# A change to a kernel

A Trainium2 kernel in raw Bass for eight cores. Each change is traced through the code before it is run; then its result is given, and at the end why.

## The inputs

From the reference program:

~~~python
kernel_name = 'mk_flamingo_gated_d1_seqx_r4_ea8c8d'
~~~

The reference program's inputs, by name, type and shape, before any split over the cores:

~~~text
x: float32 [8, 256, 1024]
ctx_4096: float32 [8, 256, 1024]
g_xattn: float32 [1]
g_ffn: float32 [1]
L0_ffn_rmsnorm_weight: float32 [1024]
L0_ffn_Wg: float32 [2752, 1024]
L0_ffn_Wu: float32 [2752, 1024]
L0_ffn_Wd: float32 [1024, 2752]
~~~

## The kernel

This version passes the check below. Parts that the changes do not touch are left out, as marked.

~~~python
import math
from contextlib import ExitStack
import concourse.bass as bass
from concourse import mybir
from concourse.alu_op_type import AluOpType as ALU
F32 = mybir.dt.float32
BF16 = mybir.dt.bfloat16
F16 = mybir.dt.float16
ACT = mybir.ActivationFunctionType
AX_X = mybir.AxisListType.X
CORES = 8
P = 128
B, L, D, I = 8, 2 * P, 1024, 2752
HALF = D // 2
HEADS = HALF // P
NT = L // P
NK = D // P
NI = -(-I // P)
LAST = I - (NI - 1) * P
# ... lines 20 to 24 left out
TAKEN = -3.0e38
LN_EPS = 1e-5
RMS_EPS = 1e-6
# ... lines 28 to 34 stand in the diff
ROW_PAIRS = 8
GS_SLOTS = 3
WORK_BANKS = 4
# ... lines 38 to 41 left out
C_INV = 6 * P
C_AGG = C_INV + 4 * P
C_SUM = C_AGG + 4 * P
C_IDENT = C_SUM + P
C_END = C_IDENT + P
def dft_constants():
# ... lines 48 to 50 left out
    for eo in range(2):
# ... lines 52 to 58 left out
        u[P - 1] += m[P:].sum(axis=0)
# ... lines 60 to 73 left out
        for kind, (m, a) in enumerate(((inv_plain, inv_plain), (inv_corr, inv_agg))):
# ... lines 75 to 87 left out
    return [(a, min(a + NK, NI)) for a in range(0, NI, NK)]
Q_AFTER = 9
RMS_LOAD = 9
# ... lines 91 to 106 stand in the diff
        TRANSPOSED += [("q", t) for t in range(NT)]
    for _t in range(NT):
        if _u == H_AFTER[_t]:
            TRANSPOSED += [("h%d" % _t, n) for n in range(len(HIDDEN_TILES))]
    TRANSPOSED += [(_u, n) for n in range(len(tiles_of(_u)))]
# ... lines 112 to 128 stand in the diff
def work_use(*name):
    at = WORK.index(name)
    return at % WORK_BANKS, sum(WORK[n] is not None for n in range(at % WORK_BANKS, at, WORK_BANKS))
def transposed_before(u, n):
    return TRANSPOSED.index((u, n))
def split(u):
    return I if u < UNITS - 1 else LAST_SPLIT
def rounded_before(u):
    return 2 * u if u < NI else 2 * NI - 1 + u - NI
def products_before(n):
    return n + sum(1 for _, p in STEPS[:n] if p == PAIRS - 1)
def program(nc, io, out):
    ctx = ExitStack()
    with ctx:
# ... lines 143 to 147 left out
        xl = sb("xl", [P, NT, D])
        raw = sb("raw", [P, WD_SLOTS * I])
# ... lines 150 to 152 left out
        ws = sb("ws", [P, 32, 2])
        rw = sb("rw", [P, UNITS, 2])
        gs_2 = sb("gs_2", [P, 4 * P])
        hmax = sb("hmax", [P, NT, len(GROUPS)])
# ... lines 157 to 159 left out
        bn = sb("bn", [P, 2, NT, 2, 6])
# ... lines 161 to 167 left out
        veps, rstd, nmr, veps2, rstd2, rr2, ms, ms2, r2, a, amx, smax, s, rs, sc = col[:15]
        hm, s_127, s2, rs2, s2g, sc2 = col[15:21]
        mv = cols[:, 48:52].rearrange("p (t k) -> p t k", t=NT)
        mv2 = cols[:, 52:56].rearrange("p (t k) -> p t k", t=NT)
        REGION = 24 * D + P // 2
        region = sb("region", [P, REGION])
        taken = [0]
        def part(n):
            taken[0] += n
            assert taken[0] <= REGION
            return region[:, taken[0] - n:taken[0]]
# ... lines 179 to 184 left out
        ck = part(2 * D).rearrange("p (t d) -> p t d", t=NT)
        KS = [quarters(part(2 * D)) for _ in range(2)]
        US = [quarters(part(2 * D)) for _ in range(2)]
        PT, S1_0 = (quarters(part(2 * D)) for _ in range(2))
        folds = part(2 * D)
        qf, kf = halves(folds[:, 0:D]), halves(folds[:, D:2 * D])
        S1, WS = [S1_0, PT], [halves(part(D)), halves(folds[:, 0:D])]
        qn = halves(part(D))
        CR = heads(part(D))
        R_room = part(D)
        R = heads(R_room)
        w_rms = ck[:, 0, :]
        W = heads(part(D))
        WT = halves(part(D))
        ODD = heads(part(HALF))
        taken[0] = 0
        hid = part(NT * I).rearrange("p (t i) -> p t i", t=NT)
# ... lines 202 to 212 stand in the diff
        work = ctx.enter_context(nc.psum_tensor("work", [P, WORK_BANKS, 512], F32))
        slots = ctx.enter_context(nc.psum_tensor("slots", [P, T_SLOTS, NK, P], F16))
# ... lines 215 to 220 left out
        k_swapped = sem("k_swapped")
        u_swapped = [sem(f"u_swapped{h}") for h in range(2)]
        x_in = [[sem(f"x_in{t}_{c}") for c in range(2)] for t in range(NT)]
        ctx_in = [sem(f"ctx_in{h}") for h in range(2)]
        fold_done = [sem(f"fold_done{h}") for h in range(2)]
        gu_in = [sem(f"gu_in{n}") for n in range(GU_SLOTS)]
        wd_in = [sem(f"wd_in{n}") for n in range(WD_RING)]
# ... lines 228 to 234 left out
        row_scale_done = sem("row_scale_done")
# ... lines 236 to 258 left out
        weighted_done = sem("weighted_done")
        held_prod_done = sem("held_prod_done")
# ... lines 261 to 290 left out
        ident = const[:, C_IDENT:C_END]
        def table(first, j):
            return const[:, first + j * P:first + (j + 1) * P]
# ... lines 294 to 301 stand in the diff
            at = (WD_SLOTS - j % WD_RING) * I
# ... lines 303 to 318 stand in the diff
            return work[:, b, :]
        def freed(*name):
            return bank_free[work_use(*name)[0]]
        def wait_emptied(eng, *name):
            b, n = work_use(*name)
            eng.wait_ge(bank_free[b], n + 1)
        def down_tiles(j):
            if j < 4:
                return wdT_0[:, :, j * P:(j + 1) * P]
            to = wdT_1 if j < 6 else wdT_2
            return to[:, :, j % 2 * P:(j % 2 + 1) * P]
        def hidden_columns(p):
            return 2 * p * P, min(2 * (p + 1) * P, I)
        x_d = io["x"].rearrange("(t p) d -> p t d", p=P)
        c_d = io["ctx"].rearrange("(t p) d -> p t d", p=P)
        wd_d = io["wd"].rearrange("(j p) i -> j p i", p=P)
        out_d = out.rearrange("(t p) d -> p t d", p=P)
        block = ctx.enter_context(nc.Block())
        @block.sync
        def _(sp):
# ... lines 339 to 356 stand in the diff
                last = ck[P - 1:P, 1, h * HALF:(h + 1) * HALF]
                for dst, src in ((US[h][64:P, 1], US[h][0:64, 0]), (US[h][1:64, 1], US[h][65:P, 0]),
                                 (US[h][0:1, 1, 1], US[h][64:65, 0, 1]),
                                 (US[h][0:1, 1, 0], last)):
                    sp.dma_start(dst, src).then_inc(u_swapped[h], 16)
            for h in range(2):
                c = slice(h * HALF, (h + 1) * HALF)
                sp.dma_start(ck[:, :, c], c_d[:, :, c]).then_inc(ctx_in[h], 16)
                if h == 0:
                    sp.dma_start(const[:, 0:C_FWDS], io["const"][:, 0:C_FWDS]).then_inc(fwd_in, 16)
                    for t in range(NT):
                        for half in range(2):
                            d = slice(half * HALF, (half + 1) * HALF)
                            sp.dma_start(xl[:, t, d], x_d[:, t, d]).then_inc(x_in[t][half], 16)
                    sp.dma_start(const[:, C_FWDS:C_FWDU], io["const"][:, C_FWDS:C_FWDU]).then_inc(fwds_in, 16)
                    load(0)
                    load(1)
                    for first, end in ((C_IDENT, C_END), (C_FWDU, C_AGG)):
                        sp.dma_start(const[:, first:end], io["const"][:, first:end]).then_inc(const_in, 16)
# ... lines 376 to 386 stand in the diff
            sp.dma_start(w_rms, io["w_rms"].partition_broadcast(P)).then_inc(rms_in, 16)
            for u in [*range(RMS_LOAD, DOWN_LOAD), NI, *range(DOWN_LOAD, NI), *range(NI + 1, UNITS)]:
                load(u)
            for n, (_, t, first, c) in enumerate(FINALS):
                last = n == len(FINALS) - 1
                sp.wait_ge(added_by_dve if last else added_by_pool, 1 if last else n + 1)
                sp.dma_start(out_d[:, t, first:first + c], xl[:, t, first:first + c]).then_inc(result_out, 16)
            sp.wait_ge(result_out, 16 * len(FINALS))
        @block.gpsimd
        def _(pool):
            done = [0]
            def weights(end):
                for u in range(done[0], end):
                    pool.wait_ge(row_inverse_done, u + 1)
                    if u < NI:
                        for g in range(2 if u < NI - 1 else 1):
                            pool.tensor_scalar(raw_gu(u)[:, g, :], raw_gu(u)[:, g, :], rw[:, u, g:g + 1], LOW_MAGIC,
                                               ALU.mult, ALU.add).then_inc(rounded_by_pool, 1)
                    else:
                        t = raw_wd(u - NI)[:, 0:split(u)]
                        pool.tensor_scalar(t, t, rw[:, u, 0:1], LOW_MAGIC, ALU.mult, ALU.add).then_inc(rounded_by_pool, 1)
                done[0] = max(end, done[0])
            def fold_second():
                c = slice(HALF, D)
                pool.wait_ge(ctx_in[1], 16)
                for dst, src, reader in ((kf, ck[:, :, c], "ks"), (qf, qn, "q")):
                    if reader == "q":
                        pool.wait_ge(queries_done, 4)
                    full(pool, reader, 0, 1)
                    pool.tensor_tensor(dst[:, 0, :], src[:, 0, :], src[:, 1, :], ALU.add).then_inc(fold_done[1], 1)
                    pool.tensor_tensor(dst[:, 1, :], src[:, 0, :], src[:, 1, :], ALU.subtract).then_inc(fold_done[1], 1)
            def key_products(h):
                for i in range(2):
# ... lines 420 to 429 stand in the diff
            pool.wait_ge(var_done, 1)
            pool.tensor_tensor(rstd, veps, minus_half[:, :], ALU.pow).then_inc(rstd_done, 1)
            weights(1)
# ... lines 433 to 442 stand in the diff
                pool.tensor_tensor(rstd2[:, t:t + 1], veps2[:, t:t + 1], minus_half[:, 0:1], ALU.pow).then_inc(rstd2_done, 1)
                pool.wait_ge(mean_sq_eps_done, t + 1)
                pool.tensor_tensor(r2[:, t:t + 1], ms2[:, t:t + 1], minus_half[:, 0:1], ALU.pow).then_inc(rms_root_done, 1)
            def multiply(n):
# ... lines 447 to 449 left out
                if p < PAIRS - 1:
                    v = gs[n % GS_SLOTS].rearrange("p (u g c) -> p u g c", u=2, g=2)
                    pool.tensor_tensor(hid[:, t, c0:c1].rearrange("p (u c) -> p u c", u=2), v[:, :, 0, :], v[:, :, 1, :],
                                       ALU.mult).then_inc(hidden_done, 1)
                else:
                    v = gs[n % GS_SLOTS]
                    pool.tensor_tensor(hid[:, t, c0:c0 + P], v[:, 0:P], v[:, P:2 * P], ALU.mult).then_inc(hidden_done, 1)
                    pool.tensor_tensor(hid[:, t, c0 + P:c1], v[:, 2 * P:2 * P + LAST], v[:, 2 * P + LAST:3 * P],
                                       ALU.mult).then_inc(hidden_done, 1)
            weights(Q_AFTER + 1)
            for n in range(len(STEPS)):
                multiply(n)
                weights(MAXED[n])
# ... lines 463 to 467 left out
            weights(UNITS - 2)
            add(0)
            weights(UNITS)
# ... lines 471 to 473 left out
        def _(act):
            done = [0]
            def empty_slot(at, out_ap, src):
                act.wait_ge(slot_full, at + 1)
                act.activation(out_ap, src, ACT.Copy, bias=-HALF_MAGIC).then_inc(slot_free, 1)
            def weights(end):
                for u in range(done[0], end):
                    if WT_SLOTS <= u < NI:
                        full(act, "gu", step_of(1, (u - WT_SLOTS) // 2))
                    j = u - NI
                    if j >= 6:
                        full(act, "gu", step_of(1, 5))
                    for n, (b0, b1) in enumerate(tiles_of(u)):
                        at = transposed_before(u, n)
                        dst = wT[:, u % WT_SLOTS, n] if u < NI else down_tiles(j)[:, b0:b1, :]
                        empty_slot(at, dst, slots[:, at % T_SLOTS, 0:b1 - b0, :])
                done[0] = max(end, done[0])
            def spread_scales(p):
# ... lines 492 to 498 stand in the diff
                act.activation(dst[:, 0:c], full(act, "sc", p)[:, 0:c], ACT.Copy).then_inc(freed("sc", p), 1)
            def normalise_second():
                act.wait_ge(fold_done[0], 4)
                for t in range(NT):
                    act.activation(qn[:, t, :], xl[:, t, HALF:D], ACT.Identity,
                                   bias=nmr[:, t:t + 1], scale=rstd[:, t:t + 1]).then_inc(queries_done, 1)
            def empty(out_ap, *name):
                act.activation(out_ap, full(act, *name), ACT.Copy).then_inc(freed(*name), 1)
            def keys(h):
                for i in range(2):
                    empty(KS[h][:, 0, i, :], "k", h, i)
# ... lines 510 to 515 stand in the diff
            def odd(h):
                if h == 1:
                    act.wait_ge(corr_done, 2)
                act.activation(ODD[:, :, :], heads(full(act, "corr", h, 1)), ACT.Copy).then_inc(freed("corr", h, 1), 1)
            def exponents(h):
                act.wait_ge(nmax_done, h + 1)
                if h == 1:
                    full(act, "wt", 0, 1)
# ... lines 524 to 529 left out
            def weight_spectra(h, step):
                if step == 0:
                    if h == 1:
                        full(act, "wf", 0, 3)
                    for i in range(2):
                        empty(WT[:, i, :], "wt", h, i)
                else:
                    for i in range(2):
                        empty(WS[h][:, i, :], "wf", h, i)
# ... lines 539 to 541 left out
            act.activation(ident16[:, :], ident, ACT.Copy).then_inc(ident_done, 1)
            act.wait_ge(gate_in, 32)
            act.activation(tanhs[:, :], gates[:, :], ACT.Tanh).then_inc(gate_done, 1)
# ... lines 545 to 556 stand in the diff
            weights(5)
            exponents(1)
            normalise_weights(1)
# ... lines 560 to 570 stand in the diff
                t, p = STEPS[n]
                wait_emptied(act, "gu", n)
                if p < PAIRS - 1:
                    v = gs[n % GS_SLOTS].rearrange("p (u g c) -> p u g c", u=2, g=2)[:, :, 0, :]
                    act.activation(v, v, ACT.Silu, scale=s[:, t:t + 1]).then_inc(silu_done, 1)
                else:
                    for v in (gs[n % GS_SLOTS][:, 0:P], gs[n % GS_SLOTS][:, 2 * P:2 * P + LAST]):
                        act.activation(v, v, ACT.Silu, scale=s[:, t:t + 1]).then_inc(silu_done, 1)
            def hidden_tiles(t):
# ... lines 580 to 587 stand in the diff
            hidden_tiles(0)
            weights(H_AFTER[1])
            spread_scales(PAIRS)
            hidden_tiles(1)
            weights(UNITS)
            spread_scales(PAIRS + 1)
        @block.vector
        def _(dve):
            done = [0]
            def link(ins, s_, n):
                ins.then_inc(s_, 1)
# ... lines 599 to 605 stand in the diff
                    dve.wait_ge(wd_in[j % WD_RING], 16 * (j // WD_RING + 1))
                    src = raw_wd(j)
                n = 2 if u < NI - 1 else 1
                dve.tensor_reduce(am[:, u, 0:n], src, AX_X, ALU.max, apply_absolute_value=True).then_inc(row_max_done, 1)
            def row_scales(u, end):
                n = 2 if u < NI - 1 else 1
                dve.wait_ge(row_max_done, end)
                dve.tensor_scalar(ws[:, u:end, 0:n], am[:, u:end, 0:n], 1.0 / QMAX, 1e-8, ALU.mult,
                                  ALU.max).then_inc(row_scale_done, end - u)
            def inverse_scales(u, end):
                n = 2 if u < NI - 1 else 1
                dve.wait_ge(row_scale_done, end)
                dve.reciprocal(rw[:, u:end, 0:n], ws[:, u:end, 0:n]).then_inc(row_inverse_done, end - u)
            def weights(end):
                for u in range(done[0], end):
                    largest_rows(u)
                    row_scales(u, u + 1)
                    inverse_scales(u, u + 1)
                done[0] = max(end, done[0])
            def fold(dst, src, n):
                dve.tensor_tensor(dst[:, n, :], src[:, 0, :], src[:, 1, :],
                                  (ALU.add, ALU.subtract)[n]).then_inc(fold_done[0], 1)
            def products(h):
                if h == 1:
                    full(dve, "corr", 0, 0)
                for i in range(2):
                    full(dve, "q", h, i)
                b = work_use("q", h, 0)[0]
                queries = work[:, b:b + 2, :]
                for n in range(2):
                    if (n, h) == (1, 1):
                        dve.wait_ge(k_swapped, 32)
# ... lines 638 to 640 left out
                    dve.tensor_tensor(PT[:, n], queries, KS[h][:, n], ALU.mult).then_inc(products_done, 1)
# ... lines 642 to 644 left out
            def correlations(h):
                even = heads(full(dve, "corr", h, 0))
                wait_emptied(dve, "corr", h, 1)
                if h == 1:
                    dve.wait_ge(exp_done, HEADS)
                dve.tensor_tensor(CR[:, :, 0:P], even, ODD[:, :, :], ALU.add).then_inc(corr_done, 1)
# ... lines 651 to 657 stand in the diff
                    dve.max(M1[:, n, :], CR[:, n, :]).then_inc(top8_done, 1)
                for n in range(HEADS):
                    dve.wait_ge(top8_done, HEADS * h + n + 1)
# ... lines 661 to 666 stand in the diff
                dve.wait_ge(top16_done, HEADS * (h + 1))
                link(dve.memset(M2[:, :, TOPK - 8:8], TAKEN), pad_done, h + 1)
                for n in range(HEADS):
                    dve.match_replace(R[:, n, :], M2[:, n, :], R[:, n, :], TAKEN).then_inc(taken16_done, 1)
            def keep(h):
                for n in range(HEADS):
                    dve.wait_ge(taken16_done, HEADS * h + n + 1)
                    dve.wait_ge(exp_done, HEADS * h + n + 1)
                    dve.scalar_tensor_tensor(out=W[:, n, :], in0=R[:, n, :], scalar=-1.0e38, in1=W[:, n, :],
                                             op0=ALU.is_lt, op1=ALU.mult, accum_out=Z[:, n:n + 1]).then_inc(mask_done, 1)
# ... lines 677 to 680 left out
            def weighted(h):
                dve.wait_ge(u_swapped[h], 64)
                for i in (2, 3):
                    full(dve, "wf", h, i)
                b = work_use("wf", h, 2)[0]
                spectrum = work[:, b:b + 2, :]
                for k in range(2):
                    dve.tensor_tensor(S1[h][:, k], US[h][:, k], spectrum, ALU.mult).then_inc(weighted_done, 1)
# ... lines 689 to 694 stand in the diff
                dve.scalar_tensor_tensor(out=xl[:, t, c], in0=full(dve, "agg", h, t), scalar=tanhs[:, 0:1],
                                         in1=xl[:, t, c], op0=ALU.mult, op1=ALU.add).then_inc(x1_done, 1)
                dve.wait_ge(x1_done, 2 * h + t + 1)
                dve.sem_inc(freed("agg", h, t), 1)
                dve.bn_stats(bn[:, 1, t, h, :], xl[:, t, c]).then_inc(stats2_done, 1)
# ... lines 700 to 702 left out
            for t in range(NT):
# ... lines 704 to 707 left out
            for t in range(NT):
# ... lines 709 to 712 left out
            dve.scalar_tensor_tensor(out=nmr, in0=mv[:, :, 0], scalar=-1.0, in1=rstd,
                                     op0=ALU.mult, op1=ALU.mult).then_inc(shift_done, 1)
            dve.wait_ge(shift_done, 1)
            for t in range(NT):
                dve.tensor_scalar(qn[:, t, :], xl[:, t, 0:HALF], rstd[:, t:t + 1], nmr[:, t:t + 1], ALU.mult,
# ... lines 718 to 721 left out
            dve.wait_ge(set_up, 2)
            weights(1)
# ... lines 724 to 742 stand in the diff
                dve.bn_aggr(mv2[:, t, :], bn[:, 1, t, :, :]).then_inc(mean2_done, 1)
                dve.wait_ge(mean2_done, t + 1)
                dve.tensor_scalar(veps2[:, t:t + 1], mv2[:, t, 1:2], LN_EPS, None, ALU.add).then_inc(var2_done, 1)
                dve.scalar_tensor_tensor(out=U[:, t, :], in0=xl[:, t, :], scalar=mv2[:, t, 0:1], in1=w_rms,
                                         op0=ALU.subtract, op1=ALU.mult).then_inc(centred_done, 1)
# ... lines 748 to 751 left out
            def mean_square(t):
                dve.wait_ge(rstd2_done, t + 1)
                link(dve.tensor_tensor(one(rr2, t), one(rstd2, t), one(rstd2, t), ALU.mult), rstd2_sq_done, t + 1)
                link(dve.tensor_tensor(one(ms, t), one(rr2, t), mv2[:, t, 1:2], ALU.mult), mean_sq_done, t + 1)
                dve.tensor_scalar(one(ms2, t), one(ms, t), RMS_EPS, None, ALU.add).then_inc(mean_sq_eps_done, 1)
            def token_scales(t):
                dve.wait_ge(rms_root_done, t + 1)
                link(dve.tensor_tensor(one(a, t), one(rstd2, t), one(r2, t), ALU.mult), norm_scale_done, t + 1)
                dve.wait_ge(token_max_done, t + 1)
                link(dve.tensor_tensor(one(smax, t), one(amx, t), one(a, t), ALU.mult), scaled_max_done, t + 1)
                link(dve.tensor_scalar(one(s, t), one(smax, t), 1.0 / QMAX, 1e-8, ALU.mult, ALU.max), token_scale_done, t + 1)
                link(dve.reciprocal(one(rs, t), one(s, t)), token_inverse_done, t + 1)
                dve.tensor_tensor(one(sc, t), one(a, t), one(rs, t), ALU.mult).then_inc(round_scale_done, 1)
                dve.tensor_scalar(one(s_127, t), one(s, t), 1.0 / QMAX, None, ALU.mult).then_inc(scale_127_done, 1)
            dve.wait_ge(rms_in, 16)
            residual(1, 0)
            normalised(0)
            mean_square(0)
            residual(1, 1)
# ... lines 771 to 773 left out
            weights(Q_AFTER + 1)
            token_scales(1)
            def gate(n):
                p = STEPS[n][1]
                bank = full(dve, "gu", n)
                wait_emptied(dve, "sc", p)
# ... lines 780 to 786 stand in the diff
                for n in range(groups[0], end):
                    t, p = STEPS[n]
                    for g, (p0, p1) in enumerate(GROUPS):
# ... lines 790 to 795 left out
            def rounded(t):
                if t == 0:
                    dve.wait_ge(scale_127_done, NT)
                dve.wait_ge(group_done, GROUPS_OF[t])
                link(dve.tensor_reduce(one(hm, t), hmax[:, t, :], AX_X, ALU.max), hidden_max_done, t + 1)
                link(dve.tensor_scalar(one(s2, t), one(hm, t), one(s_127, t), 1e-8, ALU.mult, ALU.max), hidden_scale_done, t + 1)
                link(dve.reciprocal(one(rs2, t), one(s2, t)), hidden_inverse_done, t + 1)
                link(dve.tensor_tensor(one(sc2, t), one(rs2, t), one(s, t), ALU.mult), hidden_factor_done, t + 1)
                for b0, b1 in HIDDEN_TILES:
                    x = hid[:, t, b0 * P:min(b1 * P, I)]
                    dve.tensor_scalar(x, x, one(sc2, t), LOW_MAGIC, ALU.mult, ALU.add).then_inc(hidden_rounded, 1)
                dve.tensor_scalar(one(s2g, t), one(s2, t), tanhs[:, 1:2], None, ALU.mult).then_inc(out_scale_done, 1)
            for n in range(len(STEPS)):
                gate(n)
                largest_of_groups(n - 1)
                if n == step_of(0, PAIRS - 1) + 2:
                    rounded(0)
                weights(MAXED[n])
            largest_of_groups(len(STEPS))
            rounded(1)
            def scale_down(n):
                name, t, first, c = FINALS[n]
                wait_emptied(dve, "sc", PAIRS + first // (4 * P))
                if n >= 2:
                    dve.wait_ge(added_by_pool, n - 1)
                dve.scalar_tensor_tensor(out=o[n % 2][:, 0:c], in0=full(dve, *name)[:, 0:c], scalar=one(s2g, t),
                                         in1=wsd_rows[:, first:first + c], op0=ALU.mult, op1=ALU.mult).then_inc(down_scaled, 1)
# ... lines 823 to 825 left out
            dve.wait_ge(out_scale_done, NT)
            weights(UNITS - 2)
# ... lines 828 to 831 left out
            dve.tensor_scalar(t, t, rw[:, u, 0:1], LOW_MAGIC, ALU.mult, ALU.add).then_inc(rest_rounded, 1)
# ... lines 833 to 839 left out
        def _(pe):
            done = [0]
            def use(*name):
                b, n = work_use(*name)
                if n:
                    pe.wait_ge(bank_free[b], n)
                return work[:, b, :]
            def filled(mm, *name):
                mm.then_inc(bank_full[work_use(*name)[0]], 1)
            def slot(u, n):
                at = transposed_before(u, n)
                if at >= T_SLOTS:
                    pe.wait_ge(slot_free, at - T_SLOTS + 1)
                return slots[:, at % T_SLOTS]
            def weights(end):
                for u in range(done[0], end):
                    for n, (b0, b1) in enumerate(tiles_of(u)):
                        dst = slot(u, n)
                        for blk in range(b0, b1):
                            if u < NI:
                                if blk == b0:
                                    pe.wait_ge(rounded_by_pool, rounded_before(u) + n + 1)
                                src = raw_gu(u)[:, n, (blk - b0) * P:(blk - b0 + 1) * P]
                                mm = pe.transpose(dst[:, blk - b0, :], low(src), ident16[:, :])
                            else:
                                if blk == 0:
                                    pe.wait_ge(rounded_by_pool, rounded_before(u) + 1)
                                if u == UNITS - 1 and blk == split(u) // P:
                                    pe.wait_ge(rest_rounded, 1)
                                r = rows(blk)
                                mm = pe.transpose(dst[0:r, blk - b0, :], low(raw_wd(u - NI)[:, blk * P:blk * P + r]),
                                                  ident16[:, :])
                        mm.then_inc(slot_full, 1)
                done[0] = max(end, done[0])
# ... lines 874 to 886 left out
            def held(h):
                last = ck[:, 1, h * HALF:(h + 1) * HALF].unsqueeze(1).broadcast_to([P, 2, HALF])
                spectrum("u", C_FWDU, last, h)
            def correlations(h):
                pe.wait_ge(products_done, 2 * (h + 1))
                for eo in (1, 0):
                    bank = heads(use("corr", h, eo))
                    for n in range(HEADS):
                        for kind in range(2):
                            mm = pe.matmul(bank[:, n, :], PT[:, kind, eo, n * P:(n + 1) * P], table(C_INV, 2 * kind + eo),
                                           start=(kind == 0), stop=(kind == 1))
                    filled(mm, "corr", h, eo)
            def weight_transposes(h):
                pe.wait_ge(weights_done, HEADS * (h + 1))
                for half in range(2):
                    bank = use("wt", h, half)
                    for n in range(HEADS):
                        mm = pe.transpose(bank[:, n * P:(n + 1) * P], W[:, n, half * P:(half + 1) * P], ident)
                    filled(mm, "wt", h, half)
            def weight_spectra(h):
                for i in range(4):
                    if i % 2 == 0:
                        wait_emptied(pe, "wt", h, i // 2)
                    filled(pe.matmul(use("wf", h, i), table(C_FWD, i % 2), WT[:, i // 2, :], start=True, stop=True),
                           "wf", h, i)
            def aggregate(h, t):
                bank = use("agg", h, t)
                if t == 0:
                    pe.wait_ge(weighted_done, 2 * (h + 1))
                    for j in range(4):
                        pe.matmul(bank, table(C_AGG, j), S1[h][:, j // 2, j % 2, :], start=(j == 0), stop=False)
                    pe.wait_ge(key_prod_done, 2 * (h + 1))
                    for j in range(4):
                        mm = pe.matmul(bank, table(C_AGG, j), KS[h][:, j // 2, j % 2, :], start=False, stop=(j == 3))
                else:
                    pe.wait_ge(held_prod_done, 2 * (h + 1))
                    for j in range(4):
# ... lines 924 to 929 stand in the diff
            pe.wait_ge(ident_done, 1)
            weights(1)
            correlations(0)
# ... lines 933 to 951 stand in the diff
                for k in range(NK):
                    mm = pe.transpose(dst[:, k, :], low(U[:, t, k * P:(k + 1) * P]), ident16[:, :])
                mm.then_inc(slot_full, 1)
            def gate_up(n):
                t, p = STEPS[n]
                bank = use("gu", n)
# ... lines 958 to 960 left out
                at = 2 * p % WT_SLOTS
                for k in range(NK):
                    x = qT[:, k, t * P:(t + 1) * P]
                    if p < PAIRS - 1:
                        w = wT[:, at:at + 2].rearrange("p s g k c -> p (s g) k c")[:, :, k, :]
                        mm = pe.matmul(bank, x, w, start=(k == 0), stop=(k == NK - 1))
                    else:
                        pe.matmul(bank[:, 0:2 * P], x, wT[:, at, :, k, :], start=(k == 0), stop=(k == NK - 1))
                if p == PAIRS - 1:
                    for k in range(NK):
                        mm = pe.matmul(bank[:, 2 * P:3 * P], qT[:, k, t * P:(t + 1) * P], wT[:, at + 1, 0, k, :],
                                       start=(k == 0), stop=(k == NK - 1))
                filled(mm, "gu", n)
            def hidden_tiles(t):
                for n, (b0, b1) in enumerate(HIDDEN_TILES):
                    dst = slot("h%d" % t, n)
                    pe.wait_ge(hidden_rounded, len(HIDDEN_TILES) * t + n + 1)
                    for i in range(b0, b1):
# ... lines 979 to 997 stand in the diff
                if n == Q_STEP:
                    queries(1)
                weights(TURNED[n])
                if n in SPREAD_AT:
                    spread(SPREAD_AT[n])
            hidden_tiles(0)
            def down(bank, t, j, weights_of):
                u = NI + j + weights_of.shape[2] // P - 1
                at = max(transposed_before(u, len(tiles_of(u)) - 1), transposed_before("h%d" % t, len(HIDDEN_TILES) - 1))
                pe.wait_ge(slot_free, at + 1)
                for i in range(NI):
                    n = rows(i)
                    mm = pe.matmul(bank, q2[0:n, i, t * P:(t + 1) * P], weights_of[0:n, i, :],
                                   start=(i == 0), stop=(i == NI - 1))
                return mm
            weights(H_AFTER[1])
            spread(PAIRS)
            filled(down(use("down", 0, 0), 0, 0, wdT_0), "down", 0, 0)
            hidden_tiles(1)
            weights(H_AFTER[1] + 1)
            filled(down(use("down", 1, 0), 1, 0, wdT_0), "down", 1, 0)
            weights(UNITS - 2)
            bank = use("down", 0, 1)
            down(bank[:, 0:2 * P], 0, 4, wdT_1)
            filled(down(use("down", 1, 1)[:, 0:2 * P], 1, 4, wdT_1), "down", 1, 1)
            weights(UNITS)
            spread(PAIRS + 1)
            filled(down(bank[:, 2 * P:4 * P], 0, 6, wdT_2), "down", 0, 1)
            filled(down(use("last")[:, 0:2 * P], 1, 6, wdT_2), "last")
INPUTS = {"x": "x", "ctx": "ctx_4096", "g_x": "g_xattn", "g_f": "g_ffn", "w_rms": "L0_ffn_rmsnorm_weight",
          "wd": "L0_ffn_Wd"}
def kernel(**inputs):
# ... lines 1030 to 1036 left out
    arrays["wgu"] = np.ascontiguousarray(
        np.stack([gate[:whole].reshape(NI - 1, P, D), up[:whole].reshape(NI - 1, P, D)], axis=2))
# ... lines 1039 to 1043 left out
    io = {k[3:]: nc.dram_tensor(k, a.shape, mybir.dt.from_np(a.dtype), kind="ExternalInput").ap()
# ... lines 1045 to 1049 left out
~~~

## The check

Each version is built for the chip and then run in the instruction-level simulator with its race detector on. The run must end, and the outputs must be finite and agree with the reference within bounds. A version can fail by a data race, a semaphore race, a deadlock, NaN or inf, wrong values, a read of memory that it has not written, or a refusal by the build. The simulator fills memory that was never written with NaN and refuses most reads of bytes that still belong to an earlier tile.

## Change 1, to the kernel above

~~~diff
--- before.py
+++ after.py
@@ -28,7 +28,9 @@
 assert 8 < TOPK < 16 and LAST == P // 2 and B == CORES
 UNITS = NI + NK
 PAIRS = NI // 2
-GU_SLOTS, WD_SLOTS = 4, 3
+WD_SLOTS = 3
+SLOT_OF = [0, 1, 2, 3, 0, 1, 2, 3, 0, 4, 5, 1, 2, 3, 6, 7, 0, 4, 5, 1, 2, 6]
+GU_SLOTS = 8
 WD_RING = WD_SLOTS + 1
 LAST_SPLIT = 7 * P
 WT_SLOTS = 14
@@ -91,16 +93,16 @@
 DOWN_LOAD = 21
 STEPS = [(0, 0), (0, 1), (0, 2), (0, 3), (1, 0), (0, 4), (1, 1), (0, 5), (1, 2), (1, 3), (0, 6), (1, 4), (0, 7), (1, 5),
          (0, 8), (1, 6), (0, 9), (0, 10), (1, 7), (1, 8), (1, 9), (1, 10)]
-MAXED = [11, 12, 13, 14, 15, 16, 17, 18, 19, 20, 21, 22, 23, 23, 24, 24, 25, 25, 26, 26, 26, 26]
-TURNED = [9, 9, 9, 10, 10, 11, 12, 13, 14, 15, 16, 17, 18, 19, 21, 22, 22, 23, 23, 24, 25, 25]
+MAXED = [11, 12, 13, 14, 15, 16, 17, 18, 19, 20, 21, 22, 23, 23, 24, 25, 25, 26, 26, 26, 26, 26]
+TURNED = [9, 9, 10, 12, 13, 14, 15, 16, 17, 18, 19, 20, 21, 22, 23, 23, 24, 25, 25, 26, 26, 26]
 def step_of(t, p):
     return STEPS.index((t, p))
 def evicted(n):
     free = sum(1 for t, _ in STEPS[:n + 1] if t == 1)
     return min(TURNED[n], WT_SLOTS + 2 * free) if TURNED[n] <= NI else TURNED[n]
 HIDDEN_TILES = [(0, 8), (8, 16), (16, NI)]
-H_AFTER = (25, 26)
-Q_STEP = 3
+H_AFTER = (26, 26)
+Q_STEP = 2
 TRANSPOSED = []
 for _u in range(UNITS):
     if _u == Q_AFTER:
@@ -112,17 +114,15 @@
 GROUPS = [(0, 4), (4, 8), (8, 10), (10, 11)]
 _LAST = [max(n for n, (t, _) in enumerate(STEPS) if t == h) for h in range(2)]
 GROUPS_OF = [sum(1 for _, p in STEPS[:n + 1] if any(p == g[1] - 1 for g in GROUPS)) for n in _LAST]
-SPREAD_AT = {3: 4, 5: 5, 7: 6, 9: 7, 11: 8, 13: 9, 15: 10}
-SPREAD_FIRST = 4
+SPREAD_AT = {0: 2, 1: 3, 2: 4, 4: 5, 6: 6, 8: 7, 10: 8, 12: 9, 14: 10}
 FINALS = [(("down", 0, 0), 0, 0, 4 * P), (("down", 1, 0), 1, 0, 4 * P), (("down", 1, 1), 1, 4 * P, 2 * P),
           (("down", 0, 1), 0, 4 * P, 4 * P), (("last",), 1, 6 * P, 2 * P)]
 def _two(*names):
     return [name + (i,) for name in names for i in range(2)]
 WORK = (_two(("k", 0), ("ks", 0), ("q", 0)) + [("corr", 0, 1), ("corr", 0, 0)]
-        + _two(("k", 1), ("u", 0), ("q", 1), ("u", 1)) + [("corr", 1, 1), ("corr", 1, 0)] + _two(("wt", 0))
-        + [("wf", 0, i) for i in range(4)] + [("agg", 0, 0), ("agg", 0, 1)] + _two(("wt", 1))
-        + [("wf", 1, i) for i in range(4)] + [("agg", 1, 0), ("agg", 1, 1)]
-        + [("sc", p) for p in range(SPREAD_FIRST)]
+        + _two(("k", 1), ("u", 0), ("q", 1), ("u", 1)) + [("sc", 0), None, ("corr", 1, 1), ("corr", 1, 0)] + _two(("wt", 0))
+        + [("wf", 0, i) for i in range(4)] + [("agg", 0, 0), None] + _two(("wt", 1))
+        + [("wf", 1, i) for i in range(4)] + [("agg", 0, 1), ("agg", 1, 0), ("agg", 1, 1), ("sc", 1)]
         + [name for n in range(len(STEPS))
            for name in ([("gu", n)] + ([("sc", SPREAD_AT[n])] if n in SPREAD_AT else []))]
         + [("sc", PAIRS), ("down", 0, 0), ("down", 1, 0), ("down", 0, 1), ("down", 1, 1), ("sc", PAIRS + 1), ("last",)])
@@ -202,11 +202,14 @@
         q2 = part(NI * L // 2).bitcast(BF16).rearrange("p (n l) -> p n l", n=NI)
         wdT_0 = part(NI * 2 * P).bitcast(BF16).rearrange("p (n d) -> p n d", n=NI)
         wdT_1 = part(NI * P).bitcast(BF16).rearrange("p (n d) -> p n d", n=NI)
+        more_raw = region[:, 4 * 2 * D:8 * 2 * D]
         qT = part(NK * L // 2).bitcast(BF16).rearrange("p (k l) -> p k l", k=NK)
         U_room = part(max(NT * D, I))
         U = U_room[:, 0:NT * D].rearrange("p (t d) -> p t d", t=NT)
-        srow = part(ROW_PAIRS * 4 * P).rearrange("p (n c) -> p n c", n=ROW_PAIRS)
+        srow_room = part(ROW_PAIRS * 4 * P).rearrange("p (n c) -> p n c", n=ROW_PAIRS)
         wdT_2 = wT[:, 8:11].rearrange("p s g k c -> p (s g k c)")[:, 0:NI * 2 * P].rearrange("p (n d) -> p n d", n=NI)
+        def srow(p):
+            return srow_room[:, (p + 5) % ROW_PAIRS, :]
         gs = [const[:, 0:4 * P], const[:, 4 * P:8 * P], gs_2[:, :]]
         wsd_rows = const[:, 8 * P:16 * P]
         o = gs[0:2]
@@ -294,8 +297,9 @@
         def low(ap):
             return ap.bitcast(F16).rearrange("p (n two) -> p n two", two=2)[:, :, 0]
         def raw_gu(u):
-            at, n = (u % GU_SLOTS) * 2 * D, 2 if u < NI - 1 else 1
-            return raw[:, at:at + n * D].rearrange("p (g d) -> p g d", g=n)
+            at, n = SLOT_OF[u] % 4 * 2 * D, 2 if u < NI - 1 else 1
+            room = raw if SLOT_OF[u] < 4 else more_raw
+            return room[:, at:at + n * D].rearrange("p (g d) -> p g d", g=n)
         def raw_wd(j):
             if j % WD_RING == 0:
                 return U_room[:, 0:I]
@@ -303,16 +307,21 @@
             return raw[:, at:at + I]
         def raw_range(u):
             if u < NI:
-                at = (u % GU_SLOTS) * 2 * D
+                at = SLOT_OF[u] * 2 * D
                 return at, at + (2 * D if u < NI - 1 else D)
             at = (WD_SLOTS - ((u - NI) % WD_RING or -1)) * I
-            return at, at + I
+            return (at, at + I) if at < WD_SLOTS * I else (9 * 2 * D, 9 * 2 * D + I)
         def raw_before(u):
             a0, a1 = raw_range(u)
             if u == NI:
                 return TRANSPOSED.index(("q", NT - 1)) + 1
-            over = [v for v in range(u) if raw_range(v)[0] < a1 and a0 < raw_range(v)[1]]
+            if u < NI:
+                over = [v for v in range(u) if SLOT_OF[v] == SLOT_OF[u]]
+            else:
+                over = [v for v in range(u) if (v >= NI or SLOT_OF[v] < 4) and raw_range(v)[0] < a1 and a0 < raw_range(v)[1]]
             return transposed_before(over[-1], len(tiles_of(over[-1])) - 1) + 1 if over else 0
+        def loads_before(u):
+            return sum(1 for v in range(u) if SLOT_OF[v] == SLOT_OF[u])
         def full(eng, *name):
             b, n = work_use(*name)
             eng.wait_ge(bank_full[b], n + 1)
@@ -339,18 +348,15 @@
             def load(u):
                 if raw_before(u):
                     sp.wait_ge(slot_full, raw_before(u))
+                if u < NI and SLOT_OF[u] >= 4 and not loads_before(u):
+                    full(sp, "agg", SLOT_OF[u] // 6, 1)
                 if u < NI - 1:
-                    sp.dma_start(raw_gu(u), io["wgu"][u]).then_inc(gu_in[u % GU_SLOTS], 16)
+                    sp.dma_start(raw_gu(u), io["wgu"][u]).then_inc(gu_in[SLOT_OF[u]], 16)
                 elif u == NI - 1:
-                    sp.dma_start(raw_gu(u)[:, 0, :], io["wgu_last"]).then_inc(gu_in[u % GU_SLOTS], 16)
+                    sp.dma_start(raw_gu(u)[:, 0, :], io["wgu_last"]).then_inc(gu_in[SLOT_OF[u]], 16)
                 else:
                     j = u - NI
                     sp.dma_start(raw_wd(j), wd_d[j]).then_inc(wd_in[j % WD_RING], 16)
-            def swap_keys():
-                for i in range(2):
-                    wait_emptied(sp, "k", 1, i)
-                for to in (0, 64):
-                    sp.dma_start(KS[1][to:to + 64, 1], KS[1][64 - to:P - to, 0]).then_inc(k_swapped, 16)
             def swap_held(h):
                 for i in range(2):
                     wait_emptied(sp, "u", h, i)
@@ -376,11 +382,10 @@
             for n, name in enumerate(("g_x", "g_f")):
                 sp.dma_start(gates[:, n:n + 1], io[name].partition_broadcast(P)).then_inc(gate_in, 16)
             for u in range(2, RMS_LOAD):
-                if u == GU_SLOTS:
+                if u == 4:
                     sp.dma_start(const[:, C_AGG:C_IDENT], io["const"][:, C_AGG:C_IDENT]).then_inc(agg_in, 16)
                 load(u)
-                if u == GU_SLOTS:
-                    swap_keys()
+                if u == 4:
                     swap_held(0)
             swap_held(1)
             sp.wait_ge(u_swapped[1], 64)
@@ -420,10 +425,10 @@
                     wait_emptied(pool, "wf", h, i)
                 for k in range(2):
                     pool.tensor_tensor(KS[h][:, k], KS[h][:, k], WS[h], ALU.mult).then_inc(key_prod_done, 1)
-            def held_products(h):
+            def held_products():
                 for k in range(2):
-                    pool.wait_ge(weighted_done, 2 * h + k + 1)
-                    pool.tensor_tensor(US[h][:, k], US[h][:, k], WS[h], ALU.mult).then_inc(held_prod_done, 1)
+                    pool.wait_ge(weighted_done, k + 1)
+                    pool.tensor_tensor(US[0][:, k], US[0][:, k], WS[0], ALU.mult).then_inc(held_prod_done, 1)
             pool.memset(minus_half[:, :], -0.5).then_inc(set_up, 1)
             pool.memset(ws[:, :, :], 0.0).then_inc(set_up, 1)
             pool.wait_ge(set_up, 2)
@@ -433,10 +438,9 @@
             fold_second()
             weights(5)
             key_products(0)
-            held_products(0)
+            held_products()
             weights(6)
             key_products(1)
-            held_products(1)
             weights(Q_AFTER)
             for t in range(NT):
                 pool.wait_ge(var2_done, t + 1)
@@ -492,7 +496,7 @@
                 if ROW_PAIRS <= p < PAIRS:
                     wait_emptied(act, "gu", step_of(1, p - ROW_PAIRS))
                 if p < PAIRS:
-                    dst = srow[:, p % ROW_PAIRS, :]
+                    dst = srow(p)
                 else:
                     dst = wsd_rows[:, (p - PAIRS) * 4 * P:(p - PAIRS + 1) * 4 * P]
                 c = 3 * P if p == PAIRS - 1 else 4 * P
@@ -510,6 +514,11 @@
                 if h == 0:
                     for i in range(2):
                         empty(KS[h][:, 1, i, :], "ks", h, i)
+            def swap_keys():
+                for i in range(2):
+                    wait_emptied(act, "k", 1, i)
+                for to in (0, 64):
+                    act.dma_start(KS[1][to:to + 64, 1], KS[1][64 - to:P - to, 0]).then_inc(k_swapped, 16)
             def held(h):
                 for i in range(2):
                     empty(US[h][:, 0, i, :], "u", h, i)
@@ -545,12 +554,14 @@
             weights(1)
             odd(0)
             keys(1)
+            swap_keys()
             held(0)
             exponents(0)
             weights(2)
             normalise_weights(0)
             held(1)
             weights(3)
+            spread_scales(0)
             odd(1)
             weight_spectra(0, 0)
             weight_spectra(0, 1)
@@ -560,11 +571,11 @@
             weight_spectra(1, 0)
             weight_spectra(1, 1)
             weights(Q_AFTER)
-            for p in range(SPREAD_FIRST):
-                spread_scales(p)
-            for t in range(NT):
+            spread_scales(1)
+            def round_queries(t):
                 act.wait_ge(round_scale_done, t + 1)
                 act.activation(U[:, t, :], U[:, t, :], ACT.Copy, bias=LOW_MAGIC, scale=sc[:, t:t + 1]).then_inc(tokens_rounded, 1)
+            def queries(t):
                 at = transposed_before("q", t)
                 empty_slot(at, qT[:, :, t * P:(t + 1) * P], slots[:, at % T_SLOTS])
             def silu(n):
@@ -580,8 +591,13 @@
                 for n, (b0, b1) in enumerate(HIDDEN_TILES):
                     at = transposed_before("h%d" % t, n)
                     empty_slot(at, q2[:, b0:b1, t * P:(t + 1) * P], slots[:, at % T_SLOTS, 0:b1 - b0, :])
+            round_queries(0)
+            queries(0)
+            round_queries(1)
             for n in range(len(STEPS)):
                 silu(n)
+                if n == 0:
+                    queries(1)
                 if n in SPREAD_AT:
                     spread_scales(SPREAD_AT[n])
                 weights(evicted(n))
@@ -599,7 +615,7 @@
                 dve.wait_ge(s_, n)
             def largest_rows(u):
                 if u < NI:
-                    dve.wait_ge(gu_in[u % GU_SLOTS], 16 * (u // GU_SLOTS + 1))
+                    dve.wait_ge(gu_in[SLOT_OF[u]], 16 * (loads_before(u) + 1))
                     src = raw_gu(u)
                 else:
                     j = u - NI
@@ -651,7 +667,7 @@
                 dve.tensor_tensor(CR[:, :, P:L], even, ODD[:, :, :], ALU.subtract).then_inc(corr_done, 1)
                 dve.wait_ge(corr_done, 2 * (h + 1))
                 dve.sem_inc(freed("corr", h, 0), 1)
-            def largest(h):
+            def first_largest(h):
                 if h == 1:
                     dve.wait_ge(mask_done, HEADS)
                 for n in range(HEADS):
@@ -661,6 +677,7 @@
                     if n == HEADS - 1:
                         dve.tensor_scalar(nmax[:, :], M1[:, :, 0], -1.0, None, ALU.mult).then_inc(nmax_done, 1)
                     dve.match_replace(R[:, n, :], M1[:, n, :], CR[:, n, :], TAKEN).then_inc(taken8_done, 1)
+            def next_largest(h):
                 for n in range(HEADS):
                     dve.wait_ge(taken8_done, HEADS * h + n + 1)
                     dve.max(M2[:, n, :], R[:, n, :]).then_inc(top16_done, 1)
@@ -689,6 +706,12 @@
                 dve.wait_ge(weighted_done, 2 * (h + 1))
                 for i in (2, 3):
                     dve.sem_inc(freed("wf", h, i), 1)
+            def held_products():
+                for i in range(2):
+                    wait_emptied(dve, "wf", 1, i)
+                for k in range(2):
+                    dve.wait_ge(weighted_done, 2 + k + 1)
+                    dve.tensor_tensor(US[1][:, k], US[1][:, k], WS[1], ALU.mult).then_inc(held_prod_done, 1)
             def residual(h, t):
                 c = slice(h * HALF, (h + 1) * HALF)
                 dve.wait_ge(gate_done, 1)
@@ -724,19 +747,22 @@
             products(0)
             weights(3)
             correlations(0)
-            largest(0)
+            first_largest(0)
+            next_largest(0)
             keep(0)
             products(1)
             weights(5)
             correlations(1)
+            first_largest(1)
             weighted(0)
-            largest(1)
+            next_largest(1)
             keep(1)
+            weights(6)
             residual(0, 0)
-            weights(6)
-            residual(0, 1)
             weights(7)
             weighted(1)
+            held_products()
+            residual(0, 1)
             weights(9)
             def normalised(t):
                 dve.wait_ge(stats2_done, NT + t + 1)
@@ -780,7 +806,7 @@
                 if n >= GS_SLOTS:
                     dve.wait_ge(hidden_done, products_before(n - GS_SLOTS + 1))
                 c = 4 * P if p < PAIRS - 1 else 3 * P
-                dve.tensor_tensor(gs[n % GS_SLOTS][:, 0:c], bank[:, 0:c], srow[:, p % ROW_PAIRS, 0:c],
+                dve.tensor_tensor(gs[n % GS_SLOTS][:, 0:c], bank[:, 0:c], srow(p)[:, 0:c],
                                   ALU.mult).then_inc(freed("gu", n), 1)
             groups = [0]
             def largest_of_groups(end):
@@ -924,6 +950,17 @@
                         pe.matmul(bank, table(C_AGG, j), US[h][:, j // 2, j % 2, :], start=(j == 0), stop=False)
                     mm = pe.matmul(bank, const[:, C_SUM:C_SUM + P], S1[h][:, 1, 0, :], start=False, stop=True)
                 filled(mm, "agg", h, t)
+            def spread(p):
+                if p < PAIRS:
+                    columns = [(u, g) for u in (2 * p, 2 * p + 1) for g in range(2 if u < NI - 1 else 1)]
+                else:
+                    columns = [(NI + 4 * (p - PAIRS) + j, 0) for j in range(4)]
+                pe.wait_ge(row_scale_done, columns[-1][0] + 1)
+                bank = use("sc", p)
+                for n, (u, g) in enumerate(columns):
+                    mm = pe.matmul(bank[:, n * P:(n + 1) * P], ws[:, u, g:g + 1].broadcast_to([P, P]), ident,
+                                   start=True, stop=True)
+                filled(mm, "sc", p)
             pe.wait_ge(fwd_in, 16)
             spectra(0)
             pe.wait_ge(const_in, 32)
@@ -933,19 +970,22 @@
             spectra(1)
             weights(3)
             held(1)
+            spread(0)
             correlations(1)
             weight_transposes(0)
             weight_spectra(0)
             weights(5)
             pe.wait_ge(agg_in, 16)
             aggregate(0, 0)
-            aggregate(0, 1)
             weight_transposes(1)
             weight_spectra(1)
             weights(6)
+            aggregate(0, 1)
             aggregate(1, 0)
+            weights(8)
             aggregate(1, 1)
             weights(Q_AFTER)
+            spread(1)
             def queries(t):
                 dst = slot("q", t)
                 pe.wait_ge(tokens_rounded, t + 1)
@@ -979,19 +1019,6 @@
                         r = rows(i)
                         mm = pe.transpose(dst[0:r, i - b0, :], low(hid[:, t, i * P:i * P + r]), ident16[:, :])
                     mm.then_inc(slot_full, 1)
-            def spread(p):
-                if p < PAIRS:
-                    columns = [(u, g) for u in (2 * p, 2 * p + 1) for g in range(2 if u < NI - 1 else 1)]
-                else:
-                    columns = [(NI + 4 * (p - PAIRS) + j, 0) for j in range(4)]
-                pe.wait_ge(row_scale_done, columns[-1][0] + 1)
-                bank = use("sc", p)
-                for n, (u, g) in enumerate(columns):
-                    mm = pe.matmul(bank[:, n * P:(n + 1) * P], ws[:, u, g:g + 1].broadcast_to([P, P]), ident,
-                                   start=True, stop=True)
-                filled(mm, "sc", p)
-            for p in range(SPREAD_FIRST):
-                spread(p)
             queries(0)
             for n in range(len(STEPS)):
                 gate_up(n)
~~~

### Trace

1. The diff, hunk by hunk.
- Constants: `SLOT_OF` and `GU_SLOTS = 8`, so gate/up units use eight raw slots, and `gu_in` has eight semaphores.
- Schedules: `MAXED`, `TURNED`, `H_AFTER`, `Q_STEP`, `SPREAD_AT`, and the `WORK` order with two `None` entries.
- Memory: `more_raw = region[:, 4 * 2 * D:8 * 2 * D]` for slots 4 to 7; `srow(p)` becomes a rotated row function.
- `raw_gu`, `raw_range`, `raw_before`, `loads_before`: addressing and reuse waits.
- SP: `load` gains `full(sp, "agg", SLOT_OF[u] // 6, 1)`; `swap_keys` moves to ACT.
- Pool: `held_products` handles h=0 only; DVE takes h=1, on the same `held_prod_done`.
- ACT: queries are split into rounding and emptying; spreads move.
- DVE: `largest` is split; `held_products` and residuals are reordered.
- PE: `spread` moves earlier, `aggregate(0, 1)` moves later, and `weights(8)` is inserted.

2. Bank positions. `WORK` places k0 0-1, ks0 2-3, q0 4-5, corr(0) 6-7, k1 8-9, u0 10-11, q1 12-13, u1 14-15, sc0 16, None 17, corr(1,1) 18, corr(1,0) 19, wt0 20-21, wf0 22-25, agg(0,0) 26, None 27, wt1 28-29, wf1 30-33, agg(0,1) 34, agg(1,0) 35, agg(1,1) 36, sc1 37, gu0 38. `b:b + 2` views need b at most 2: q0 and q1 give bank 0, wf(0,2)=24 gives 0, wf(1,2)=32 gives 0. All are adjacent pairs. `work_use` counts only names that are not None, so counts skip the gaps. PE fills in this order: `spread(0)` after `held(1)`, `aggregate(0, 1)` after `weight_spectra(1)`, `spread(1)` before gu0.

3. First-half layout of `region`, in units of D. `ck = part(2 * D)` is 0-2. `KS` is 2-4 and 4-6. `US` is 6-8 and 8-10. `PT` is 10-12, `S1_0` 12-14, `folds` 14-16. Lines 179 to 184 are left out; `quarters`, `halves` and `heads` are used but not printed. The second layout, from `taken[0] = 0`, sums to 5504+2816+5632+2816+1024+2752+4096 = 24640 = 24·1024+64, which fills `REGION` exactly. The space fits.

4. What does `more_raw` overlap? It is 8D to 16D. Slot 4 (`SLOT_OF[u] % 4 * 2 * D` = 0) is 8-10, which is `US[1]`. Slot 5 is 10-12, `PT`, which is also `S1[1]` by `S1 = [S1_0, PT]`. Slot 6 is 12-14, `S1_0`. Slot 7 is 14-16, `folds`, whose first half is `WS[1]`.

5. Which wait guards the first load into slot 4? The first unit is 9 (`SLOT_OF[9]` = 4). `raw_before(9)`: no earlier v has slot 4, so it is 0 and no `slot_full` wait is made. Then `SLOT_OF[u] >= 4 and not loads_before(u)` gives `full(sp, "agg", 4 // 6, 1)` = agg(0,1), position 34, bank 2. Slot 5 (unit 10) also gives 5 // 6 = 0, agg(0,1). Slot 6 (unit 14) and slot 7 (unit 15) give agg(1,1).

6. Who still uses those bytes after agg(0,1) is filled? PE issues `aggregate(0, 1)`, `aggregate(1, 0)`, `weights(8)`, `aggregate(1, 1)`. `aggregate(1, 0)` reads `S1[h][:, j // 2, j % 2, :]` with h=1, which is slot 5. `aggregate(1, 1)` reads `US[h][:, j // 2, j % 2, :]`, which is slot 4, and `S1[h][:, 1, 0, :]`, which is slot 5. Both follow the increment that SP waits for. DVE also writes `US[1][:, k]` in `held_products`, and `weighted(1)` writes `S1[1]`. `aggregate(0, 1)` needs only `held_prod_done` 2, which the Pool's half supplies.

7. Does SP's earlier program close it? Before unit 9, SP runs loads 2 to 8, `swap_held(1)`, `sp.wait_ge(u_swapped[1], 64)` and the `w_rms` load. Load 8 reuses slot 0 over unit 4, so it waits for unit 4's transposes. `u_swapped[1]` at 64 says that `US[1]` has been swapped, not that it has been consumed. No printed wait in that stretch comes from `aggregate(1, *)`. The DMA `sp.dma_start(raw_gu(u), io["wgu"][u])` for unit 9 is therefore unordered with the PE read and the DVE in-place write of `US[1]`, and unit 10 with the reads of `PT`. The Trainium skill says that engines order themselves only through semaphores. This is a fault on every schedule as an order, and likely an actual overwrite, since unit 9 may be issued while PE is two aggregates away.

8. Semaphore sharing. Can PE's wait for `held_prod_done` 2 be met by DVE's two increments? DVE reaches `held_products` after wf(1,2..3) are filled, which PE does before `aggregate(0, 1)`, and nothing printed on DVE waits for Pool's h=0 pair. The two pairs are unordered. However, PE's `weights(6)` waits for `rounded_by_pool` of unit 5, issued by Pool after its `held_products()`, and the Pool queue is FIFO with that wait at unit 5. By the time of the wait, Pool's pair should already be counted. This is an ambiguity that a strict checker may report, but a weaker case than step 7.

9. Remaining places. `swap_keys` on ACT waits for both k1 banks emptied, which ACT's own `keys(1)` increments; no cycle. `srow(p)` maps p=0..7 to (p+5)%8, a bijection. Early rows: sc0 goes to row 5, starting at 20544+2560 = 23104 words, above `ODD`'s end at 23040; sc1 goes to row 6, at 23616. Both clear the live attention parts. Splitting `largest` keeps the `taken8_done` waits. For wf(1,0..1), DVE waits emptied before reading `WS[1]`.

10. Weighing. The certain missing order is unit 9's DMA into 8D-10D while `US[1]` is still in use, with unit 10 over `PT`. The guard names the first half's aggregate where the second half's is still to run. The shared `held_prod_done` is the second candidate, possibly reported as a semaphore race. No deadlock shows in the order. The forecast is a data race between the SP load and PE or DVE accesses.

Verdict before the run: it fails with a data race (chance of passing: 4 in 100).

### Result

The version failed with a data race.

~~~text
RaceCondition: Single-core race (core 0)
WRITE(region) without proper synchronization with prior op WRITE(region) which is DVE instruction #96, but this WRITE is only synchronized with DVE instructions through #89. The current op is SDMA packets on HWDGE queue of SP (qSPDynamicHW) engines 0,1,2,3,4,5,6,7,8,9,10,11,12,13,14,15 (#31 on engine 0).
Prior Instruction I-846 : DVE TensorTensor wait:S[weighted_done]>=3 out=[dt.float32@region_set+8192:[[24640, 128], [1, 1024]]] in=[dt.float32@region_set+8192:[[24640, 128], [1, 1024]], dt.float32@region_set+14336:[[24640, 128], [1, 1024]]] op=AluOpType.mult  update:S[held_prod_done]++1
Current Instruction I-94 :  SP DMACopy wait:S[bank_full2]>=9 out=[dt.float32@region_set+8192:[[24640, 128], [1, 2048]]] in=[dt.float32@in_wgu_set+2359296:[[2048, 128], [1, 2048]]] queue=qSPDynamicHW mode=Copy oob_is_err=True cce_op=AluOpType.bypass single_packet=False ant_dge_precooked=True  update:S[gu_in4]+=16
~~~

## Trying a fix

Steps 5 to 7 found it: I-94 is unit 9's load into `US[1]`, released by `bank_full2` 9, agg(0,1), while I-846, DVE #96, belongs to `held_products`. Every upper slot needs agg(1,1). Step 8's unordered `held_prod_done` pairs lack an order too; a DVE wait for 2 supplies it.

~~~diff
--- before.py
+++ after.py
@@ -350,5 +350,5 @@
                     sp.wait_ge(slot_full, raw_before(u))
                 if u < NI and SLOT_OF[u] >= 4 and not loads_before(u):
-                    full(sp, "agg", SLOT_OF[u] // 6, 1)
+                    full(sp, "agg", 1, 1)
                 if u < NI - 1:
                     sp.dma_start(raw_gu(u), io["wgu"][u]).then_inc(gu_in[SLOT_OF[u]], 16)
@@ -708,4 +708,5 @@
                     dve.sem_inc(freed("wf", h, i), 1)
             def held_products():
+                dve.wait_ge(held_prod_done, 2)
                 for i in range(2):
                     wait_emptied(dve, "wf", 1, i)
~~~

Agg(1,1) is filled only after PE has waited for `held_prod_done` 4 and issued every read of `US[1]` and `S1[1]`, so units 9 and 10 land afterwards. It needs units up to 7 only, so no cycle appears. The Pool pair counted by the new DVE wait depends on `weighted(0)`, which DVE issues earlier. The risk left is a fault in the new schedules or in left-out lines that the first race hid. Chance of passing: 82 in 100.

The patched version passed the check.

The pass confirms that units 9 and 10 are ordered; it was not run on a chip. The new SP wait cures the reported race. "Every upper slot needs agg(1,1)" is false: slot 6 is `S1_0`, whose last printed reader is `aggregate(0, 1)`. The change already made slots 6 and 7 wait for agg(1,1), so the patch moves only slots 4 and 5, and both need it. The DVE wait answers no message, and no run tested it alone. It holds DVE's pair behind Pool's, which gives the two pairs the order that step 8 found missing.

## Why change 1 failed

The rule, from the Trainium skill, is that engines synchronise only through semaphores: a load over bytes that other engines use must wait for a count raised after the last such use. Before the change every gate/up slot lay in `raw`, so no such load could reach `US[1]` or `PT`.

A chip could be harmed too: weights could overwrite live products, or DVE could overwrite loaded weights.

The trace in hindsight. The forecast was right. Steps 4 to 7 decided it.

Step 6 is false in "needs only `held_prod_done` 2": `use("agg", 0, 1)` also makes PE wait for `bank_free[2]` at 8, the emptying of `("wf", 1, 0)`. That still leaves `held_products` unordered with the load.

Step 4 rested on the layout of step 3 with lines left out; the message's 8192 and 14336 confirm `US[1]` and `WS[1]`. Its list is also incomplete: by step 3's own sums, 8D to 16D covers the end of `q2`, all of `wdT_0` and most of `wdT_1` in the second layout. No fault follows from that, because ACT writes those tiles only after `slot_full` counts that come after the transposes of all the gate/up units.

Step 8's doubt has two sides. On the values, its own last argument holds. PE's `weights(6)` waits for the rounding of unit 5, which Pool issues after its pair, so both Pool counts are in before `aggregate(0, 1)` waits for 2, and DVE's counts cannot release it early. On the order, a count that a wait does not need is safe when it is ordered after the wait or after the counts that the wait needed. In the printed code of the change DVE's pair is ordered after neither. No run reported a semaphore race there. The patched version adds a DVE wait at that place, so its pass does not show what the check says without one.

To carry over. When load buffers are laid over regions still in use, list for each slot the last reader and writer of those bytes, in-place products moved to another engine included, and check that the slot's first-load wait comes after them all.
